# A change to a kernel

A Trainium2 kernel in Tile for eight cores. Each change is traced through the code before it is run; then its result is given, and at the end why.

## The inputs

From the reference program:

~~~python
kernel_name = 'mk_vit_tower_d1_tok_img256_4c2545'
~~~

The reference program's inputs, by name, type and shape, before any split over the cores:

~~~text
x: bfloat16 [16, 3, 512, 512]
L0_tok_W: bfloat16 [256, 768]
L0_tok_b: bfloat16 [256]
L0_attn_w_qkv: bfloat16 [256, 768]
L0_attn_w_out: bfloat16 [256, 256]
L0_attn_b_out: bfloat16 [256]
L0_attn_kan_a: bfloat16 [256]
L0_attn_kan_b: bfloat16 [256]
L0_ffn_sW1: bfloat16 [256, 256]
L0_ffn_sb1: bfloat16 [256]
L0_ffn_sW2: bfloat16 [256, 128]
L0_ffn_sb2: bfloat16 [128]
L0_ffn_sW3: bfloat16 [128, 256]
L0_ffn_sb3: bfloat16 [256]
L0_ffn_eW1: bfloat16 [4, 256, 128]
L0_ffn_eb1: bfloat16 [4, 128]
L0_ffn_eW2: bfloat16 [4, 128, 64]
L0_ffn_eb2: bfloat16 [4, 64]
L0_ffn_eW3: bfloat16 [4, 64, 256]
L0_ffn_eb3: bfloat16 [4, 256]
L0_ffn_gW: bfloat16 [256, 4]
L0_ffn_gb: bfloat16 [4]
~~~

## The kernel

This version passes the check below. Lines that stand in the diff are not repeated here, as marked.

~~~python
# ... lines 1 to 3 stand in the diff
from concourse import bass, mybir
F32 = mybir.dt.float32
BF16 = mybir.dt.bfloat16
F16 = mybir.dt.float16
I16 = mybir.dt.int16
ACTF = mybir.ActivationFunctionType
ALU = mybir.AluOpType
AX = mybir.AxisListType
PSUM = bass.MemoryType.PSUM
NTOK = 1024
# ... lines 14 to 58 stand in the diff
        ident[p, 1, 128 + p] = 1.0
    sel = np.zeros((5, 2, 128), np.float32)
    for e in range(4):
        sel[e, e // 2, (e % 2) * 64:(e % 2) * 64 + 64] = 1.0
    mag = np.full((1, 2, 128), 3072.0, np.float32)
    for p in range(128):
        if (p // 32) % 2 == 0:
# ... lines 66 to 82 stand in the diff
        t = {}
        shapes = dict(ru=F16, rv=F16, rr=BF16, mask=F32, rep=BF16, ident=BF16, sel=BF16, mag=F16)
        for n, d in shapes.items():
            a = cs[n]
            t[n] = C.tile(list(a.shape), d, name="c_" + n)
            nc.gpsimd.dma_start(out=t[n][:], in_=nc.inline_tensor(a, name="tab_" + n)[:, :])
        self.t = t
        self.id3 = t["ident"][:].rearrange("p (t f) -> p t f", t=2)
        self.ones256 = C.tile([128, 128], BF16, name="ones256")
        nc.vector.memset(self.ones256[:], 1.0 / 256.0)
        self.ones32 = C.tile([128, 32], BF16, name="ones32")
        nc.vector.memset(self.ones32[:], 1.0)
        self.onesr = C.tile([1, 128], BF16, name="onesr")
        nc.vector.memset(self.onesr[:], 1.0)
        self.row4096 = C.tile([1, 512], F16, name="row4096")
        nc.vector.memset(self.row4096[:], 4096.0)
        self.epst = C.tile([128, 1], F32, name="epst")
        nc.vector.memset(self.epst[:], EPS)
        self.lncs = C.tile([128, 1], F32, name="lncs")
        nc.vector.memset(self.lncs[:], float(np.log(CSC / WSC)))
        def vec(name, pat, shape, **kw):
            b = C.tile(shape, BF16, name="b_" + name)
            nc.gpsimd.dma_start(out=b[:], in_=pat)
            f = C.tile(shape, F32, name="f_" + name)
            nc.gpsimd.tensor_copy(f[:], b[:])
            return f
        with nc.allow_non_contiguous_dma("small bias vectors"):
            self.tokb = vec("tokb", ins["L0_tok_b"][:].rearrange("(t p) -> p t", p=128), [128, 2])
            self.bout = vec("bout", ins["L0_attn_b_out"][:].rearrange("(t p) -> p t", p=128), [128, 2])
            self.sb1 = vec("sb1", ins["L0_ffn_sb1"][:].rearrange("(t p) -> p t", p=128), [128, 2])
            self.sb2 = vec("sb2", ins["L0_ffn_sb2"][:].rearrange("(t p) -> p t", p=128), [128, 1])
            self.eb1 = vec("eb1", ins["L0_ffn_eb1"][:, :].rearrange("e p -> p e"), [128, 4])
            self.eb2 = vec("eb2", ins["L0_ffn_eb2"][:, :].rearrange("(r e) f -> (e f) r", e=2), [128, 2])
        self.wt = C.tile([128, 16, 2, 128], BF16, name="wt")
        with self.tc.sbuf_pool(name="wtmp", bufs=1) as W:
            wn = W.tile([128, 2, 768], BF16, name="wn")
            nc.sync.dma_start(out=wn[:], in_=ins["L0_tok_W"][:, :].rearrange("(t p) k -> p t k", p=128))
            w2 = W.tile([128, 2, 16, 128], BF16, name="w2")
            nc.gpsimd.memset(w2[:], 0.0)
            for et in range(2):
                src = wn[:, et, :].rearrange("p (r x) -> p x r", x=16)
                nc.vector.tensor_copy(w2[:, et, :, 0:48], src)
                nc.gpsimd.tensor_copy(w2[:, et, :, 64:112], src)
            idn = self.id3[:, 0, 0:128]
            for q in range(4):
                ps = self.pd()
                pb = ps[:].bitcast(BF16).rearrange("p (x t f) -> p x t f", x=4, t=2)
                for x in range(4):
                    for et in range(2):
                        nc.tensor.transpose(pb[:, x, et, :], w2[:, et, 4 * q + x, :], idn)
                nc.vector.tensor_copy(self.wt[:, 4 * q:4 * q + 4, :, :], pb)
            wq = W.tile([128, 2, 768], BF16, name="wq")
            nc.sync.dma_start(out=wq[:], in_=ins["L0_attn_w_qkv"][:, :].rearrange("(t p) k -> p t k", p=128))
            self.wqd = C.tile([128, 2, 4, 2, 2, 32], F16, name="wqd")
            self.wkd = C.tile([128, 2, 4, 2, 2, 32], F16, name="wkd")
            self.wk = C.tile([128, 2, 256], F16, name="wk")
            self.wv = C.tile([128, 2, 256], F16, name="wv")
            for et in range(2):
                nc.vector.tensor_scalar_mul(self.wk[:, et, :], wq[:, et, 256:512], WSC)
                nc.vector.tensor_scalar_mul(self.wv[:, et, :], wq[:, et, 512:768], WSC)
                for m in range(2):
                    for dst, off in ((self.wqd, 0), (self.wkd, 256)):
                        nc.vector.tensor_scalar_mul(
                            dst[:, et, :, :, m, :].rearrange("p h j d -> p (h j) d"),
                            wq[:, et, off:off + 256].rearrange("p (h d) -> p h d", d=32), WSC)
        def wload(name, pat, shape):
            b = C.tile(shape, BF16, name="w_" + name)
            nc.gpsimd.dma_start(out=b[:], in_=pat)
            return b
        self.wo = wload("wo", ins["L0_attn_w_out"][:, :].rearrange("(t p) k -> p t k", p=128), [128, 2, 256])
        self.sw1 = wload("sw1", ins["L0_ffn_sW1"][:, :].rearrange("(t p) k -> p t k", p=128), [128, 2, 256])
        self.sw2 = wload("sw2", ins["L0_ffn_sW2"][:, :].rearrange("(t p) k -> p t k", p=128), [128, 2, 128])
        self.sw3 = wload("sw3", ins["L0_ffn_sW3"][:, :], [128, 256])
        self.ew1 = C.tile([128, 4, 2, 128], BF16, name="ew1")
        self.ew2 = C.tile([128, 4, 64], BF16, name="ew2")
        self.ew3 = C.tile([128, 2, 256], BF16, name="ew3")
        for e in range(4):
            nc.gpsimd.dma_start(out=self.ew1[:, e, :, :], in_=ins["L0_ffn_eW1"][e, :, :].rearrange("(t p) k -> p t k", p=128))
            nc.gpsimd.dma_start(out=self.ew2[:, e, :], in_=ins["L0_ffn_eW2"][e, :, :])
            nc.gpsimd.dma_start(out=self.ew3[64 * (e % 2):64 * (e % 2) + 64, e // 2, :], in_=ins["L0_ffn_eW3"][e, :, :])
        self.gw = wload("gw", ins["L0_ffn_gW"][:, :].rearrange("(t p) k -> p t k", p=128), [128, 2, 4])
        self.gb = wload("gb", ins["L0_ffn_gb"][:].rearrange("(o k) -> o k", o=1), [1, 4])
        self.b3 = C.tile([5, 256], BF16, name="b3")
        nc.gpsimd.dma_start(out=self.b3[0:4, :], in_=ins["L0_ffn_eb3"][:, :])
        nc.gpsimd.dma_start(out=self.b3[4:5, :], in_=ins["L0_ffn_sb3"][:].rearrange("(o k) -> o k", o=1))
        self.kan_weights()
# ... lines 169 to 187 stand in the diff
                        n = tA + tB + tC
                        x = 1 if n % 2 == 0 else 0
# ... lines 190 to 211 stand in the diff
        nc = self.nc
        xt = self.xt[b]
        for et in range(2):
            ps = [self.pd(), self.pd()]
            for px in range(16):
                for half in range(2):
                    r = slice(64 * half, 64 * half + 48)
                    nc.tensor.matmul(ps[half][:].rearrange("p (n w) -> p n w", n=16),
# ... lines 220 to 277 stand in the diff
                kt = 2 * p2 + i
# ... lines 279 to 290 stand in the diff
                hp = 2 * hp2 + i
                o = pc[:, CW * i:CW * i + CW]
                for et in range(2):
# ... lines 294 to 467 stand in the diff
                ts_ = slice(128 * n, 128 * n + 128)
                o = ps[:, 256 * i:256 * i + 256]
                nc.tensor.matmul(o, lhsT=s2[:, ts_], rhs=self.sw3[:], start=True, stop=False)
# ... lines 471 to 522 stand in the diff
        tc, nc = self.tc, self.nc
        grp = [list(range(8))]
# ... lines 525 to 531 stand in the diff
                eng = nc.sync if r % 2 == 0 else nc.scalar
                eng.dma_start(out=self.out[2 * r + b, :, :].rearrange("(n p) e -> p n e", p=128),
                              in_=every[r, :, :].rearrange("p (n e) -> p n e", n=8))
def body(tc, ins, out, dev=False):
    K(tc, ins, out, dev).run()
def kernel(tc, ins, outs):
    body(tc, ins, outs[0])
~~~

## The check

Each version is built for the chip and then run in the instruction-level simulator with its race detector on. The run must end, and the outputs must be finite and agree with the reference within bounds. A version can fail by a data race, a semaphore race, a deadlock, NaN or inf, wrong values, a read of memory that it has not written, or a refusal by the build. The simulator fills memory that was never written with NaN and refuses most reads of bytes that still belong to an earlier tile. Tile gives a tile its slot at its first write; tiles of one tag take their slots in the order in which the code first writes them, while other ready work may be reordered; a deadlock over slots is found when the kernel is built.

## Change 1, to the kernel above

~~~diff
--- before.py
+++ after.py
@@ -1,3 +1,5 @@
+import itertools
+from collections import deque
 import numpy as np
 import ml_dtypes
 import concourse.tile as tile
@@ -14,45 +16,41 @@
 CW = 512
 CSC = 65536.0 / (4.0 * np.pi)
 WSC = 16.0
-MR = 1.5 * 2.0**23 * 1024.0
+MR = 1.5 * 2.0**23 * 2048.0
 SINSC = float(2.0 * np.pi / 65536.0 * (1.0 - 1e-6))
 PSC = 32.0 ** -0.5
 EPS = 1e-5
 def input_shard_spec():
     return {"x": (("core_a", "core_b", "hbm"), None, None, None)}
 def _consts():
-    ru = np.zeros((128, 128), np.float32)
-    rv = np.zeros((128, 2, 64), np.float32)
+    ru = np.zeros((128, 2, 128), np.float32)
+    rv = np.zeros((128, 64), np.float32)
     for j in range(4):
         for g in range(8):
-            for u in range(16):
-                tA, i = divmod(u, 8)
-                c = g * 16 + u
-                ru[32 * j + g, c] = 33.0
-                ru[32 * j + 8 + g, c] = 33.0 + 64.0 * i
-            for v in range(16):
-                tB, bq = divmod(v, 8)
-                c = (g % 4) * 16 + v
-                rv[32 * j + g, g // 4, c] = 2.0 + 4.0 * bq
-                rv[32 * j + 8 + g, g // 4, c] = 2.0 + 4.0 * bq
+            for u in range(32):
+                c = (g % 4) * 32 + u
+                ru[32 * j + g, g // 4, c] = 17.0
+                ru[32 * j + 8 + g, g // 4, c] = 17.0 + 32.0 * (u % 16)
+            for v in range(8):
+                c = g * 8 + v
+                rv[32 * j + g, c] = 2.0 + 4.0 * (v % 4)
+                rv[32 * j + 8 + g, c] = 2.0 + 4.0 * (v % 4)
         for c in range(128):
-            ru[32 * j + 16, c] = 3076.0 if (c % 16) < 8 else 3072.0
+            ru[32 * j + 16, :, c] = 3076.0 if (c % 32) < 16 else 3072.0
         for c in range(64):
-            rv[32 * j + 16, :, c] = 3076.0 if (c % 16) < 8 else 3072.0
-    rr = np.zeros((128, 2, 2, 32), np.float32)
+            rv[32 * j + 16, c] = 3076.0 if (c % 8) < 4 else 3072.0
+    rr = np.zeros((128, 2, 32), np.float32)
     for p in range(128):
-        sp, g4 = p // 64, (p % 64) // 16
         for s in range(2):
-            for i in range(2):
-                rr[p, s, i, 8 * (2 * s + sp) + 4 * i + g4] = 1.0
-    mask = np.zeros((128, 4, 16), np.float32)
+            rr[p, s, 16 * s + p // 8] = 1.0
+    mask = np.zeros((128, 4, 8), np.float32)
     for p in range(128):
-        mask[p, (p // 16) % 4, :] = 1.0
-    rep = np.zeros((8, 2, 128), np.float32)
-    for i in range(8):
+        mask[p, p // 32, :] = 1.0
+    rep = np.zeros((16, 2, 128), np.float32)
+    for i in range(16):
         for t in range(2):
-            for g in range(8):
-                rep[i, t, g * 16 + t * 8 + i] = 1.0
+            for g in range(4):
+                rep[i, t, g * 32 + t * 16 + i] = 1.0
     ident = np.zeros((128, 2, 256), np.float32)
     for p in range(128):
         ident[p, 0, p] = 1.0
@@ -66,17 +64,22 @@
             mag[0, 1, p] = 3076.0
     h = np.float16
     bf = ml_dtypes.bfloat16
-    return dict(ru=ru.astype(h), rv=rv.reshape(128, 128).astype(h), rr=rr.reshape(128, 128).astype(bf),
-                mask=mask.reshape(128, 64).astype(np.float32), rep=rep.reshape(8, 256).astype(bf),
-                ident=ident.reshape(128, 512).astype(bf), sel=sel.reshape(5, 256).astype(bf),
-                mag=mag.reshape(1, 256).astype(h))
+    return dict(ident=ident.reshape(128, 512).astype(bf), mag=mag.reshape(1, 256).astype(h),
+                ru=ru.reshape(128, 256).astype(h), rv=rv.astype(h), rr=rr.reshape(128, 64).astype(bf),
+                mask=mask.reshape(128, 32).astype(np.float32), rep=rep.reshape(16, 256).astype(bf),
+                sel=sel.reshape(5, 256).astype(bf))
 class K:
     def __init__(self, tc, ins, out, dev):
         self.tc, self.nc, self.ins, self.out, self.dev = tc, tc.nc, ins, out, dev
+        self.lag = deque()
     def pa(self):
         return self.psa.tile([128, 1024], F32, name="pa")
     def pd(self):
         return self.psd.tile([128, 512], F32, name="pd")
+    def pump(self, n=1):
+        for _ in range(n):
+            if self.lag:
+                self.lag.popleft()()
     def setup(self):
         nc, ins, C = self.nc, self.ins, self.const
         cs = _consts()
@@ -169,19 +172,19 @@
     def kan_weights(self):
         nc, ins, C = self.nc, self.ins, self.const
         with self.tc.sbuf_pool(name="ktmp", bufs=1) as W:
-            ab = W.tile([8, 2, 16, 2], BF16, name="ab")
+            ab = W.tile([16, 2, 8, 2], BF16, name="ab")
             for n, k in enumerate(("L0_attn_kan_a", "L0_attn_kan_b")):
-                nc.sync.dma_start(out=ab[:, n, :, :].rearrange("p q r -> p (q r)"),
-                                  in_=ins[k][:].rearrange("(i w) -> i w", i=8))
-            fr = W.tile([8, 2, 2, 16], F32, name="fr")
+                nc.gpsimd.dma_start(out=ab[:, n, :, :].rearrange("p q r -> p (q r)"),
+                                    in_=ins[k][:].rearrange("(i w) -> i w", i=16))
+            fr = W.tile([16, 2, 2, 8], F32, name="fr")
             nc.vector.tensor_tensor(fr[:, 0, :, :], ab[:, :, :, 1], ab[:, :, :, 0], ALU.add)
             nc.vector.tensor_tensor(fr[:, 1, :, :], ab[:, :, :, 1], ab[:, :, :, 0], ALU.subtract)
-            fq = W.tile([8, 2, 2, 2, 8], F32, name="fq")
-            for b in range(8):
-                hi, lo = fr[:, :, :, 8 + b], fr[:, :, :, 7 - b]
+            fq = W.tile([16, 2, 2, 2, 4], F32, name="fq")
+            for b in range(4):
+                hi, lo = fr[:, :, :, 4 + b], fr[:, :, :, 3 - b]
                 nc.vector.tensor_tensor(fq[:, :, 0, :, b], hi, lo, ALU.add)
                 nc.vector.tensor_tensor(fq[:, :, 1, :, b], hi, lo, ALU.subtract)
-            gc = W.tile([8, 2, 2, 2, 8], BF16, name="gc")
+            gc = W.tile([16, 2, 2, 2, 4], BF16, name="gc")
             for tA in range(2):
                 for tC in range(2):
                     for tB in range(2):
@@ -190,22 +193,22 @@
                         nc.vector.tensor_scalar_mul(gc[:, tA, tC, tB, :], fq[:, tC, tB, x, :], 1.0 if n < 2 else -1.0)
             ps = self.pd()
             for tA in range(2):
-                nc.tensor.matmul(ps[:, 0:32], lhsT=self.t["rep"][:, 128 * tA:128 * tA + 128],
+                nc.tensor.matmul(ps[:, 0:16], lhsT=self.t["rep"][:, 128 * tA:128 * tA + 128],
                                  rhs=gc[:, tA, :, :, :].rearrange("p c b q -> p (c b q)"),
                                  start=(tA == 0), stop=(tA == 1))
-            self.wT = C.tile([128, 2, 64], BF16, name="wT")
+            self.wT = C.tile([128, 2, 32], BF16, name="wT")
             mk = self.t["mask"][:].rearrange("p (g v) -> p g v", g=4)
             for m in range(2):
-                src = ps[:, 16 * m:16 * m + 16].rearrange("p (o v) -> p o v", o=1).to_broadcast([128, 4, 16])
+                src = ps[:, 8 * m:8 * m + 8].rearrange("p (o v) -> p o v", o=1).to_broadcast([128, 4, 8])
                 nc.vector.tensor_tensor(self.wT[:, m, :].rearrange("p (g v) -> p g v", g=4), mk, src, ALU.mult)
     def load_x(self, b):
         nc = self.nc
-        xt = self.xp.tile([128, 16, 512], BF16, name="xt")
+        xt = self.big.tile([128, 16, 512], BF16, name="big")
         x = self.ins["x"]
         for half in range(2):
             for c in range(3):
                 src = x[b, c, 256 * half:256 * half + 256, :].rearrange("(n y) w -> y n w", y=16)
-                eng = nc.sync if (c % 2 == 0) else nc.scalar
+                eng = nc.scalar if (half == 1 and b == 0) else nc.sync
                 eng.dma_start(out=xt[64 * half + 16 * c:64 * half + 16 * c + 16, :, :], in_=src)
         self.xt[b] = xt
     def embed(self, b):
@@ -220,58 +223,88 @@
                                      lhsT=self.wt[r, px, et, :],
                                      rhs=xt[r, :, :].rearrange("p n (w x) -> p n w x", x=16)[:, :, :, px],
                                      start=(px == 0), stop=(px == 15))
+                if px % 4 == 3:
+                    yield
             for half in range(2):
                 sl = slice(CW * half, CW * half + CW)
                 nc.vector.tensor_scalar_add(self.h[b][:, et, sl], ps[half][:], self.tokb[:, et:et + 1])
-    def ln(self, b, c, bias, cdt):
+        yield
+    def ln(self, h, hb, n, bias, fast):
+        nc, wk = self.nc, self.work
+        nc.gpsimd.tensor_copy(hb, h)
+        yield
+        pm = self.pd()
+        for et in range(2):
+            nc.tensor.matmul(pm[:, 0:n], lhsT=self.ones256[:], rhs=hb[:, et, :], start=(et == 0), stop=(et == 1))
+        hc = wk.tile([128, 2, CW], F32, name="hc")
+        sq = wk.tile([128, 2, CW], BF16, name="sq")
+        for et in range(2):
+            nc.vector.tensor_tensor(hc[:, et, 0:n], h[:, et, :], pm[:, 0:n], ALU.subtract)
+            if fast:
+                nc.scalar.activation(sq[:, et, 0:n], hc[:, et, 0:n], ACTF.Square)
+            else:
+                nc.vector.tensor_tensor(sq[:, et, 0:n], hc[:, et, 0:n], hc[:, et, 0:n], ALU.mult)
+        for _ in range(3):
+            yield
+        pv = self.pd()
+        for et in range(2):
+            nc.tensor.matmul(pv[:, 0:n], lhsT=self.ones256[:], rhs=sq[:, et, 0:n], start=(et == 0), stop=(et == 1))
+        yield
+        lv = wk.tile([128, CW], F32, name="lv")
+        nc.scalar.activation(lv[:, 0:n], pv[:, 0:n], ACTF.Ln, bias=self.epst[:])
+        rs = wk.tile([128, CW], F32, name="rs")
+        if bias is None:
+            nc.scalar.activation(rs[:, 0:n], lv[:, 0:n], ACTF.Exp, scale=-0.5)
+        else:
+            nc.scalar.activation(rs[:, 0:n], lv[:, 0:n], ACTF.Exp, scale=-0.5, bias=bias[:])
+        yield
+        self.lnout = hc, rs
+    def ln1(self, b, c, fast):
         nc, wk = self.nc, self.work
         sl = slice(CW * c, CW * c + CW)
-        h = self.h[b][:, :, sl]
-        hb = self.hb[b][:, :, sl]
-        nc.gpsimd.tensor_copy(hb, h)
-        pm = self.pd()
+        hb = wk.tile([128, 2, CW], BF16, name="hb")
+        yield from self.ln(self.h[b][:, :, sl], hb[:], CW, self.lncs, fast)
+        hc, rs = self.lnout
+        xn = wk.tile([128, 2, CW], F16, name="xn", bufs=2)
         for et in range(2):
-            nc.tensor.matmul(pm[:], lhsT=self.ones256[:], rhs=self.hb[b][:, et, sl], start=(et == 0), stop=(et == 1))
-        hc = wk.tile([128, 2, CW], cdt, name="hc")
-        for et in range(2):
-            nc.vector.tensor_tensor(hc[:, et, :], self.h[b][:, et, sl], pm[:], ALU.subtract)
-        sq = wk.tile([128, 2, CW], BF16, name="sq")
-        nc.scalar.activation(sq[:], hc[:], ACTF.Square)
-        pv = self.pa()
-        for et in range(2):
-            nc.tensor.matmul(pv[:, 0:CW], lhsT=self.ones256[:], rhs=sq[:, et, :], start=(et == 0), stop=(et == 1))
-        lv = wk.tile([128, CW], F32, name="lv")
-        nc.scalar.activation(lv[:], pv[:, 0:CW], ACTF.Ln, bias=self.epst[:])
-        rs = wk.tile([128, CW], F32, name="rs")
-        if bias is None:
-            nc.scalar.activation(rs[:], lv[:], ACTF.Exp, scale=-0.5)
-        else:
-            nc.scalar.activation(rs[:], lv[:], ACTF.Exp, scale=-0.5, bias=bias[:])
-        return hc, rs
-    def qkv(self, b, c):
+            nc.vector.tensor_tensor(xn[:, et, :], hc[:, et, :], rs[:], ALU.mult)
+        self.xn[b, c] = xn
+        yield
+    def kproj(self, b, c, fast):
         nc, wk = self.nc, self.work
         sl = slice(CW * c, CW * c + CW)
-        hc, rs = self.ln(b, c, self.lncs, F32)
-        xn = wk.tile([128, 2, CW], F16, name="xn")
-        for et in range(2):
-            nc.vector.tensor_tensor(xn[:, et, :], hc[:, et, :], rs[:], ALU.mult)
+        xn = self.xn[b, c]
+        engs = [nc.sync, nc.gpsimd, nc.scalar] if fast else [nc.sync]
+        n = 0
         for t in range(2):
             ps = self.pd()
             for et in range(2):
                 nc.tensor.matmul(ps[:], lhsT=self.wk[:, et, 128 * t:128 * t + 128], rhs=xn[:, et, :], start=(et == 0), stop=False)
             nc.tensor.matmul(ps[:], lhsT=self.t["mag"][:, 0:128], rhs=self.row4096[:], start=False, stop=True)
             y = ps[:].bitcast(I16).rearrange("p (n s) -> p n s", s=2)[:, :, 0]
-            hi = wk.tile([128, CW], F16, name="hi")
-            lo = wk.tile([128, CW], F16, name="lo")
+            hi = wk.tile([128, CW], F16, name="hi", bufs=2)
+            lo = wk.tile([128, CW], F16, name="lo", bufs=2)
             nc.vector.tensor_scalar(hi[:], y, MR, MR, ALU.add, ALU.subtract)
             nc.vector.tensor_tensor(lo[:], y, hi[:], ALU.subtract)
-            ys = self.ys[b][t]
-            for s in range(4):
-                for j in range(4):
-                    eng = nc.sync if (j % 2 == 0) else nc.gpsimd
-                    src = slice(32 * j + 8 * s, 32 * j + 8 * s + 8)
-                    eng.dma_start(out=ys[32 * j:32 * j + 8, s, sl], in_=hi[src, :])
-                    eng.dma_start(out=ys[32 * j + 8:32 * j + 16, s, sl], in_=lo[src, :])
+            ys = self.ys[t]
+            for hp in range(2):
+                for s in range(4):
+                    for j in (2 * hp, 2 * hp + 1):
+                        src = slice(32 * j + 8 * s, 32 * j + 8 * s + 8)
+                        for x, q in ((0, hi), (1, lo)):
+                            engs[n % len(engs)].dma_start(out=ys[32 * j + 8 * x:32 * j + 8 * x + 8, s, sl], in_=q[src, :])
+                            n += 1
+            yield
+    def qv(self, b, c, fast):
+        nc = self.nc
+        sl = slice(CW * c, CW * c + CW)
+        xn = self.xn[b, c]
+        for hp in range(4):
+            ps = self.pd()
+            for et in range(2):
+                nc.tensor.matmul(ps[:], lhsT=self.wqd[:, et, hp, :, :, :].rearrange("p j m d -> p (j m d)"), rhs=xn[:, et, :], start=(et == 0), stop=(et == 1))
+            nc.vector.tensor_scalar_mul(self.qT[b][:, hp, sl], ps[:], 1.0 / CSC)
+            yield
         for p2 in range(2):
             ps = self.pd()
             for i in range(2):
@@ -279,12 +312,12 @@
                 for et in range(2):
                     nc.tensor.matmul(ps[:, 256 * i:256 * i + 256], lhsT=xn[:, et, 128 * kt:128 * kt + 128],
                                      rhs=self.wv[:, et, :], start=(et == 0), stop=(et == 1))
-            nc.scalar.mul(self.vt[b][:, 4 * c + 2 * p2:4 * c + 2 * p2 + 2, :], ps[:].rearrange("p (i f) -> p i f", i=2), 1.0 / CSC)
-        for hp in range(4):
-            ps = self.pd()
-            for et in range(2):
-                nc.tensor.matmul(ps[:], lhsT=self.wqd[:, et, hp, :, :, :].rearrange("p j m d -> p (j m d)"), rhs=xn[:, et, :], start=(et == 0), stop=(et == 1))
-            nc.vector.tensor_scalar_mul(self.qT[b][:, hp, sl], ps[:], 1.0 / CSC)
+            nc.vector.tensor_scalar_mul(self.vt[b][:, 4 * c + 2 * p2:4 * c + 2 * p2 + 2, :], ps[:].rearrange("p (i f) -> p i f", i=2), 1.0 / CSC)
+            yield
+    def mc(self, b, c):
+        nc = self.nc
+        sl = slice(CW * c, CW * c + CW)
+        xn = self.xn[b, c]
         for hp2 in range(2):
             pc = self.pa()
             for i in range(2):
@@ -294,174 +327,224 @@
                     nc.tensor.matmul(o, lhsT=self.wkd[:, et, hp, :, :, :].rearrange("p j m d -> p (j m d)"), rhs=xn[:, et, :], start=(et == 0), stop=False)
                 nc.tensor.matmul(o, lhsT=self.t["mag"][:, 128:256], rhs=self.row4096[:], start=False, stop=True)
             y = pc[:].bitcast(I16).rearrange("p (h n s) -> p h n s", h=2, s=2)[:, :, :, 0]
-            nc.scalar.activation(self.mc[b][:, 2 * hp2:2 * hp2 + 2, sl], y, ACTF.Sin, scale=SINSC)
-    def kan(self, b, hp, c):
+            nc.scalar.activation(self.kT[b][:, 2 * hp2:2 * hp2 + 2, sl], y, ACTF.Sin, scale=SINSC)
+            self.pump()
+            yield
+    def sin_tile(self, pp, name, bufs):
+        o = self.uvp.tile([128, 2, CW], BF16, name=name, bufs=bufs)
+        y = pp[:].bitcast(I16).rearrange("p (h n s) -> p h n s", h=2, s=2)[:, :, :, 0]
+        self.nc.scalar.activation(o[:], y, ACTF.Sin, scale=SINSC)
+        return o
+    def kan(self, b):
         nc = self.nc
-        t, j0 = hp // 2, 2 * (hp % 2)
-        sl = slice(CW * c, CW * c + CW)
-        ys = self.ys[b][t]
-        rv = self.t["rv"][:].rearrange("p (i f) -> p i f", i=2)
-        rr = self.t["rr"][:].rearrange("p (s i f) -> p s i f", s=2, i=2)
-        uv = {}
-        for s in range(2):
-            for kind in range(2):
-                pp = [self.pa(), self.pa()]
+        ru = self.t["ru"][:].rearrange("p (k f) -> p k f", k=2)
+        rv = self.t["rv"]
+        rr = self.t["rr"][:].rearrange("p (s f) -> p s f", s=2)
+        def T(P, st, g, jj, m):
+            v, u = st["v"], st["u"]
+            Tt = self.pd()
+            for sp in range(2):
                 for k in range(2):
+                    q = 64 * sp + 32 * k
+                    nc.tensor.matmul(Tt[q:q + 32, :], lhsT=self.wT[:, m, :], rhs=u[sp, k][:, jj, :],
+                                     start=True, stop=True, tile_position=(0, q))
+            z = self.zp.tile([128, CW], BF16, name="z")
+            nc.vector.tensor_tensor(z[:], Tt[:], v[:, jj, :], ALU.mult)
+            st["z", jj, m] = z
+        def R(blk, st, g, hp, sl):
+            if g == 0:
+                blk["P"] = self.pd()
+            P = blk["P"]
+            for jj in range(2):
+                for m in range(2):
+                    q = 32 * (2 * jj + m)
+                    nc.tensor.matmul(P[q:q + 32, :], lhsT=rr[:, g, :], rhs=st["z", jj, m][:],
+                                     start=(g == 0), stop=(g == 1), tile_position=(0, q), skip_group_check=True)
+            if g == 1:
+                nc.vector.tensor_tensor(self.kT[b][:, hp, sl], P[:], self.kT[b][:, hp, sl], ALU.mult)
+        for c in range(2):
+            sl = slice(CW * c, CW * c + CW)
+            for hp in range(4):
+                t, j0 = hp // 2, 2 * (hp % 2)
+                ys = self.ys[t]
+                blk = {}
+                for g in range(2):
+                    st = {"u": {}}
+                    for x in range(5):
+                        pp = self.pa()
+                        for jj in range(2):
+                            r = slice(32 * (j0 + jj), 32 * (j0 + jj) + 32)
+                            o = pp[:, CW * jj:CW * jj + CW]
+                            if x == 0:
+                                for sp in range(2):
+                                    nc.tensor.matmul(pp[64 * sp:64 * sp + 64, CW * jj:CW * jj + CW], lhsT=rv[r, :],
+                                                     rhs=ys[r, 2 * g + sp, sl], start=True, stop=True, tile_position=(r.start, 64 * sp))
+                            else:
+                                sp, k = divmod(x - 1, 2)
+                                nc.tensor.matmul(o, lhsT=ru[r, k, :], rhs=ys[r, 2 * g + sp, sl], start=True, stop=True,
+                                                 tile_position=(r.start, 0))
+                        if x == 0:
+                            st["v"] = self.sin_tile(pp, "vb", 3)
+                        else:
+                            st["u"][sp, k] = self.sin_tile(pp, "ub", 9)
+                        self.pump()
+                        yield
                     for jj in range(2):
-                        j = j0 + jj
-                        r = slice(32 * j, 32 * j + 32)
-                        if kind == 0:
-                            nc.tensor.matmul(pp[jj][:, CW * k:CW * k + CW], lhsT=self.t["ru"][r, :],
-                                             rhs=ys[r, 2 * s + k, sl], start=True, stop=True, tile_position=(32 * j, 0))
-                        else:
-                            for sp in range(2):
-                                nc.tensor.matmul(pp[jj][64 * sp:64 * sp + 64, CW * k:CW * k + CW], lhsT=rv[r, k, :],
-                                                 rhs=ys[r, 2 * s + sp, sl], start=True, stop=True, tile_position=(32 * j, 64 * sp))
-                for jj in range(2):
-                    o = self.uvp.tile([128, 2, CW], BF16, name="ub" if kind == 0 else "vb")
-                    y = pp[jj][:].bitcast(I16).rearrange("p (h n s) -> p h n s", h=2, s=2)[:, :, :, 0]
-                    nc.scalar.activation(o[:], y, ACTF.Sin, scale=SINSC)
-                    uv[s, jj, kind] = o
-        P = self.psp.tile([128, CW], F32, name="pp")
-        for s in range(2):
-            for jj in range(2):
-                u, v = uv[s, jj, 0], uv[s, jj, 1]
-                for i in range(2):
-                    for m in range(2):
-                        T = self.pd()
-                        r = slice(64 * i, 64 * i + 64)
-                        for sp in range(2):
-                            nc.tensor.matmul(T[64 * sp:64 * sp + 64, :], lhsT=self.wT[r, m, :], rhs=u[r, sp, :],
-                                             start=True, stop=True, tile_position=(64 * i, 64 * sp))
-                        z = self.zp.tile([128, CW], BF16, name="z")
-                        nc.vector.tensor_tensor(z[:], T[:], v[:, i, :], ALU.mult)
-                        q = 32 * (2 * jj + m)
-                        nc.tensor.matmul(P[q:q + 32, :], lhsT=rr[:, s, i, :], rhs=z[:],
-                                         start=(s == 0 and i == 0), stop=(s == 1 and i == 1), tile_position=(0, q),
-                                         skip_group_check=True)
-        nc.vector.tensor_tensor(self.kT[b][:, hp, sl], P[:], self.mc[b][:, hp, sl], ALU.mult)
-    def attn(self, b, t, qc):
+                        for m in range(2):
+                            self.lag.append(lambda st=st, g=g, jj=jj, m=m: T(None, st, g, jj, m))
+                    self.lag.append(lambda blk=blk, st=st, g=g, hp=hp, sl=sl: R(blk, st, g, hp, sl))
+    def attn(self, b):
         nc = self.nc
-        qs = slice(256 * qc, 256 * qc + 256)
-        av = self.psv.tile([128, 512], F32, name="av")
-        for kt in range(8):
-            ks = slice(128 * kt, 128 * kt + 128)
-            S = self.pa()
-            for hl in range(2):
-                for jj in range(2):
-                    r = slice(64 * jj, 64 * jj + 64)
-                    nc.tensor.matmul(S[:, 512 * jj + 256 * hl:512 * jj + 256 * hl + 256],
-                                     lhsT=self.kT[b][r, 2 * t + hl, ks], rhs=self.qT[b][r, 2 * t + hl, qs],
-                                     start=True, stop=True, tile_position=(64 * jj, 0))
-            p = self.ptp.tile([128, 2, 2, 256], BF16, name="pt")
-            nc.scalar.activation(p[:].rearrange("p j h q -> p (j h q)"), S[:], ACTF.Exp, scale=PSC)
+        def AV(blk, p, kt, t):
+            if kt == 0:
+                blk["av"] = self.pd()
+            av = blk["av"]
             for hl in range(2):
                 for jj in range(2):
                     j = 2 * hl + jj
                     h = 4 * t + j
-                    o = slice(32 * j, 32 * j + 32)
-                    nc.tensor.matmul(av[o, 0:256], lhsT=self.vt[b][:, kt, 32 * h:32 * h + 32], rhs=p[:, jj, hl, :],
+                    nc.tensor.matmul(av[32 * j:32 * j + 32, 0:256], lhsT=self.vt[b][:, kt, 32 * h:32 * h + 32], rhs=p[:, jj, hl, :],
                                      start=(kt == 0), stop=(kt == 7), tile_position=(0, 32 * j), skip_group_check=True)
             for hl in range(2):
                 for jj in range(2):
                     j = 2 * hl + jj
-                    o = slice(32 * j, 32 * j + 32)
-                    nc.tensor.matmul(av[o, 256:512], lhsT=self.ones32[:], rhs=p[:, jj, hl, :],
+                    nc.tensor.matmul(av[32 * j:32 * j + 32, 256:512], lhsT=self.ones32[:], rhs=p[:, jj, hl, :],
                                      start=False, stop=(kt == 7), tile_position=(0, 32 * j), skip_group_check=True)
-        wk = self.work
-        lg = wk.tile([128, 256], F32, name="lg")
-        nc.scalar.activation(lg[:], av[:, 256:512], ACTF.Ln)
-        rc = wk.tile([128, 256], F32, name="rc")
-        nc.scalar.activation(rc[:], lg[:], ACTF.Exp, scale=-1.0)
-        nc.vector.tensor_tensor(self.oT[b][:, t, qs], av[:, 0:256], rc[:], ALU.mult)
-    def ffn(self, b, c):
+            if kt == 7:
+                rc = self.work.tile([128, 256], F32, name="rc")
+                nc.vector.reciprocal(rc[:], av[:, 256:512])
+                nc.vector.tensor_tensor(self.oT[b][:, t, blk["qs"]], av[:, 0:256], rc[:], ALU.mult)
+        for qc in range(4):
+            qs = slice(256 * qc, 256 * qc + 256)
+            for t in range(2):
+                blk = {"qs": qs}
+                for kt in range(8):
+                    ks = slice(128 * kt, 128 * kt + 128)
+                    S = self.pa()
+                    for hl in range(2):
+                        for jj in range(2):
+                            r = slice(64 * jj, 64 * jj + 64)
+                            nc.tensor.matmul(S[:, 512 * jj + 256 * hl:512 * jj + 256 * hl + 256],
+                                             lhsT=self.kT[b][r, 2 * t + hl, ks], rhs=self.qT[b][r, 2 * t + hl, qs],
+                                             start=True, stop=True, tile_position=(64 * jj, 0))
+                    p = self.ptp.tile([128, 2, 2, 256], BF16, name="pt")
+                    nc.scalar.activation(p[:].rearrange("p j h q -> p (j h q)"), S[:], ACTF.Exp, scale=PSC)
+                    self.pump()
+                    self.lag.append(lambda blk=blk, p=p, kt=kt, t=t: AV(blk, p, kt, t))
+                    yield
+    def ffn(self, b, off, N, fast=False):
         nc, wk = self.nc, self.work
-        sl = slice(CW * c, CW * c + CW)
+        nt = N // 128
+        sl = slice(off, off + N)
+        h2 = wk.tile([128, 2, CW], F32, name="h2")
+        hb2 = wk.tile([128, 2, CW], BF16, name="hb2", bufs=2)
         for et in range(2):
             ps = self.pd()
             for t in range(2):
-                nc.tensor.matmul(ps[:], lhsT=self.wo[:, t, 128 * et:128 * et + 128], rhs=self.oT[b][:, t, sl], start=(t == 0), stop=(t == 1))
-            nc.vector.scalar_tensor_tensor(self.h[b][:, et, sl], ps[:], self.bout[:, et:et + 1], self.h[b][:, et, sl], ALU.add, ALU.add)
-        hc, rs = self.ln(b, c, None, F32)
-        xn = wk.tile([128, 2, CW], BF16, name="xn2")
+                nc.tensor.matmul(ps[:, 0:N], lhsT=self.wo[:, t, 128 * et:128 * et + 128], rhs=self.oT[b][:, t, sl], start=(t == 0), stop=(t == 1))
+            nc.vector.scalar_tensor_tensor(h2[:, et, 0:N], ps[:, 0:N], self.bout[:, et:et + 1], self.h[b][:, et, sl], ALU.add, ALU.add)
+        yield
+        yield from self.ln(h2[:, :, 0:N], hb2[:, :, 0:N], N, None, fast)
+        hc, rs = self.lnout
+        xn = wk.tile([128, 2, CW], BF16, name="xn2", bufs=2)
         for et in range(2):
-            nc.vector.tensor_tensor(xn[:, et, :], hc[:, et, :], rs[:], ALU.mult)
+            nc.vector.tensor_tensor(xn[:, et, 0:N], hc[:, et, 0:N], rs[:, 0:N], ALU.mult)
+        yield
+        yield
         pg = self.pd()
-        g3 = pg[:, 0:16].rearrange("p (n e) -> p n e", n=4)
-        for n in range(4):
+        g3 = pg[:, 0:4 * nt].rearrange("p (n e) -> p n e", n=nt)
+        for n in range(nt):
             for et in range(2):
                 nc.tensor.matmul(g3[:, n, :], lhsT=xn[:, et, 128 * n:128 * n + 128], rhs=self.gw[:, et, :], start=(et == 0), stop=False)
             nc.tensor.matmul(g3[:, n, :], lhsT=self.onesr[:], rhs=self.gb[:], start=False, stop=True)
+        yield
         V = nc.vector
         def small(name, shape, d=F32):
             return wk.tile(shape, d, name=name)
         def bc(a):
-            return a[:].rearrange("p (n o) -> p n o", o=1).to_broadcast([128, 4, 4])
-        mx = small("mx", [128, 4])
+            return a[:].rearrange("p (n o) -> p n o", o=1).to_broadcast([128, nt, 4])
+        mx = small("mx", [128, nt])
         V.tensor_reduce(mx[:], g3, AX.X, ALU.max)
-        ex = small("ex", [128, 4, 4])
+        ex = small("ex", [128, nt, 4])
         V.tensor_tensor(ex[:], g3, bc(mx), ALU.subtract)
+        yield
         nc.scalar.activation(ex[:], ex[:], ACTF.Exp)
-        sm = small("sm", [128, 4])
+        sm = small("sm", [128, nt])
         V.tensor_reduce(sm[:], ex[:], AX.X, ALU.add)
         V.reciprocal(sm[:], sm[:])
-        pr = small("pr", [128, 4, 4])
+        pr = small("pr", [128, nt, 4])
         V.tensor_tensor(pr[:], ex[:], bc(sm), ALU.mult)
-        cnt = small("cnt", [128, 4, 4])
+        cnt = small("cnt", [128, nt, 4])
         V.memset(cnt[:], 0.0)
-        cmpt = small("cmpt", [128, 4, 4])
+        cmpt = small("cmpt", [128, nt, 4])
         for e in range(4):
             pe = pr[:, :, e:e + 1]
             if e > 0:
-                V.tensor_tensor(cmpt[:, :, 0:e], pe.to_broadcast([128, 4, e]), pr[:, :, 0:e], ALU.is_gt)
+                V.tensor_tensor(cmpt[:, :, 0:e], pe.to_broadcast([128, nt, e]), pr[:, :, 0:e], ALU.is_gt)
             V.memset(cmpt[:, :, e:e + 1], 0.0)
             if e < 3:
-                V.tensor_tensor(cmpt[:, :, e + 1:4], pe.to_broadcast([128, 4, 3 - e]), pr[:, :, e + 1:4], ALU.is_ge)
+                V.tensor_tensor(cmpt[:, :, e + 1:4], pe.to_broadcast([128, nt, 3 - e]), pr[:, :, e + 1:4], ALU.is_ge)
             V.tensor_tensor(cnt[:], cnt[:], cmpt[:], ALU.add)
         V.tensor_scalar(cnt[:], cnt[:], 1.5, None, ALU.is_lt)
         V.tensor_reduce(mx[:], pr[:], AX.X, ALU.max)
         V.tensor_tensor(pr[:], pr[:], bc(mx), ALU.subtract)
+        yield
+        yield
         nc.scalar.activation(pr[:], pr[:], ACTF.Exp)
+        yield "PRE"
         V.tensor_tensor(pr[:], pr[:], cnt[:], ALU.mult)
         V.tensor_reduce(sm[:], pr[:], AX.X, ALU.add)
         V.reciprocal(sm[:], sm[:])
-        wt = small("wtt", [128, 4, 5], BF16)
+        wt = small("wtt", [128, nt, 5], BF16)
         V.memset(wt[:], 1.0)
         V.tensor_tensor(wt[:, :, 0:4], pr[:], bc(sm), ALU.mult)
+        yield
         pt = self.pd()
         ptb = pt[:].bitcast(BF16)
-        for n in range(4):
+        for n in range(nt):
             nc.tensor.transpose(ptb[0:5, 128 * n:128 * n + 128], wt[:, n, :], self.id3[:, 0, 0:128])
         wT = small("wTt", [5, CW], BF16)
-        V.tensor_copy(wT[:], ptb[0:5, 0:CW])
+        V.tensor_copy(wT[:, 0:N], ptb[0:5, 0:N])
+        yield
         s1 = wk.tile([128, 2, CW], BF16, name="s1")
         for q in range(2):
             ps = self.pd()
             for et in range(2):
-                nc.tensor.matmul(ps[:], lhsT=self.sw1[:, et, 128 * q:128 * q + 128], rhs=xn[:, et, :], start=(et == 0), stop=(et == 1))
-            V.tensor_scalar(s1[:, q, :], ps[:], self.sb1[:, q:q + 1], 0.0, ALU.add, ALU.max)
+                nc.tensor.matmul(ps[:, 0:N], lhsT=self.sw1[:, et, 128 * q:128 * q + 128], rhs=xn[:, et, 0:N], start=(et == 0), stop=(et == 1))
+            V.tensor_scalar(s1[:, q, 0:N], ps[:, 0:N], self.sb1[:, q:q + 1], 0.0, ALU.add, ALU.max)
+            yield
+        e1s = []
+        for e in range(4):
+            pe1 = self.pd()
+            for et in range(2):
+                nc.tensor.matmul(pe1[:, 0:N], lhsT=self.ew1[:, e, et, :], rhs=xn[:, et, 0:N], start=(et == 0), stop=(et == 1))
+            e1 = wk.tile([128, CW], BF16, name="e1", bufs=4)
+            if fast:
+                nc.scalar.activation(e1[:, 0:N], pe1[:, 0:N], ACTF.Relu, bias=self.eb1[:, e:e + 1])
+            else:
+                V.tensor_scalar(e1[:, 0:N], pe1[:, 0:N], self.eb1[:, e:e + 1], 0.0, ALU.add, ALU.max)
+            e1s.append(e1)
+            yield
         s2 = wk.tile([128, CW], BF16, name="s2")
         ps = self.pd()
         for q in range(2):
-            nc.tensor.matmul(ps[:], lhsT=self.sw2[:, q, :], rhs=s1[:, q, :], start=(q == 0), stop=(q == 1))
-        V.tensor_scalar(s2[:], ps[:], self.sb2[:, 0:1], 0.0, ALU.add, ALU.max)
+            nc.tensor.matmul(ps[:, 0:N], lhsT=self.sw2[:, q, :], rhs=s1[:, q, 0:N], start=(q == 0), stop=(q == 1))
+        V.tensor_scalar(s2[:, 0:N], ps[:, 0:N], self.sb2[:, 0:1], 0.0, ALU.add, ALU.max)
+        yield
         g2 = wk.tile([128, 2, CW], BF16, name="g2")
         for r in range(2):
-            pe2 = self.pa()
+            pe2 = self.pd()
             for q in range(2):
                 e = 2 * r + q
-                pe1 = self.pa()
-                for et in range(2):
-                    nc.tensor.matmul(pe1[:, 0:CW], lhsT=self.ew1[:, e, et, :], rhs=xn[:, et, :], start=(et == 0), stop=(et == 1))
-                e1 = wk.tile([128, CW], BF16, name="e1")
-                nc.scalar.activation(e1[:], pe1[:, 0:CW], ACTF.Relu, bias=self.eb1[:, e:e + 1])
-                nc.tensor.matmul(pe2[64 * q:64 * q + 64, 0:CW], lhsT=self.ew2[:, e, :], rhs=e1[:], start=True, stop=True, tile_position=(0, 64 * q))
+                nc.tensor.matmul(pe2[64 * q:64 * q + 64, 0:N], lhsT=self.ew2[:, e, :], rhs=e1s[e][:, 0:N], start=True, stop=True, tile_position=(0, 64 * q))
             e2 = wk.tile([128, CW], BF16, name="e2")
-            nc.scalar.activation(e2[:], pe2[:, 0:CW], ACTF.Relu, bias=self.eb2[:, r:r + 1])
+            V.tensor_scalar(e2[:, 0:N], pe2[:, 0:N], self.eb2[:, r:r + 1], 0.0, ALU.add, ALU.max)
             pw = self.pd()
-            nc.tensor.matmul(pw[:], lhsT=self.t["sel"][:, 128 * r:128 * r + 128], rhs=wT[:], start=True, stop=True)
-            V.tensor_tensor(g2[:, r, :], pw[:], e2[:], ALU.mult)
-        for n2 in range(2):
+            nc.tensor.matmul(pw[:, 0:N], lhsT=self.t["sel"][:, 128 * r:128 * r + 128], rhs=wT[:, 0:N], start=True, stop=True)
+            V.tensor_tensor(g2[:, r, 0:N], pw[:, 0:N], e2[:, 0:N], ALU.mult)
+            yield
+        yield
+        for n2 in range(nt // 2):
             ps = self.pd()
             for i in range(2):
                 n = 2 * n2 + i
@@ -471,52 +554,89 @@
                 for r in range(2):
                     nc.tensor.matmul(o, lhsT=g2[:, r, ts_], rhs=self.ew3[:, r, :], start=False, stop=False)
                 for et in range(2):
-                    nc.tensor.matmul(o, lhsT=self.hb[b][:, et, CW * c + 128 * n:CW * c + 128 * n + 128], rhs=self.id3[:, et, :], start=False, stop=False)
+                    nc.tensor.matmul(o, lhsT=hb2[:, et, ts_], rhs=self.id3[:, et, :], start=False, stop=False)
                 nc.tensor.matmul(o, lhsT=wT[:, ts_], rhs=self.b3[:], start=False, stop=True)
-            nc.scalar.copy(self.res[b][:, 4 * c + 2 * n2:4 * c + 2 * n2 + 2, :], ps[:].rearrange("p (i f) -> p i f", i=2))
+            r0 = off // 128 + 2 * n2
+            dst = self.res[b][:, r0:r0 + 2, :]
+            if fast:
+                nc.scalar.copy(dst, ps[:].rearrange("p (i f) -> p i f", i=2))
+            else:
+                V.tensor_copy(dst, ps[:].rearrange("p (i f) -> p i f", i=2))
+            yield
+    def drive(self, main, fillers, rate):
+        acc, n = 0.0, 0
+        pending = list(fillers)
+        for _ in main:
+            n += 1
+            acc += rate
+            while acc >= 1.0:
+                acc -= 1.0
+                for f in pending:
+                    if f[0] <= n:
+                        try:
+                            next(f[1])
+                        except StopIteration:
+                            pending.remove(f)
+                        break
+        for f in pending:
+            for _ in f[1]:
+                pass
+    def until(self, gen, mark):
+        for x in gen:
+            yield
+            if x == mark:
+                return
+    def flush(self):
+        while self.lag:
+            self.pump()
     def run(self):
         tc, nc = self.tc, self.nc
         P = lambda n, b: tc.sbuf_pool(name=n, bufs=b)
         Q = lambda n, b: tc.psum_pool(name=n, bufs=b)
-        with (P("const", 1) as self.const, P("pers", 1) as pers,
-              Q("psa", 2) as self.psa, Q("psd", 2) as self.psd, Q("psp", 1) as self.psp, Q("psv", 1) as self.psv):
-            self.xt = {}
-            mk = lambda n, s, d: [pers.tile(s, d, name=f"{n}{b}") for b in range(2)]
-            self.h = mk("h", [128, 2, NTOK], F32)
-            self.hb = mk("hb", [128, 2, NTOK], BF16)
-            self.qT = mk("qT", [128, 4, NTOK], BF16)
-            self.kT = mk("kT", [128, 4, NTOK], BF16)
-            self.mc = self.kT
-            self.vt = mk("vt", [128, 8, 256], BF16)
-            self.oT = mk("oT", [128, 2, NTOK], BF16)
-            self.res = mk("res", [128, 8, 256], BF16)
-            self.ys = [[pers.tile([128, 4, NTOK], F16, name=f"ys{b}{t}") for t in range(2)] for b in range(2)]
-            with P("xp", 2) as self.xp:
-                self.load_x(0)
-                self.setup()
-                self.load_x(1)
-                for b in range(2):
-                    for t in range(2):
-                        nc.gpsimd.memset(self.ys[b][t][:], 4096.0)
-                for b in range(2):
-                    self.embed(b)
-            with P("work", 1) as self.work:
-                for b in range(2):
-                    for c in range(2):
-                        self.qkv(b, c)
-                with P("uvpX", 6) as self.uvp, P("zp", 4) as self.zp, P("ptp", 3) as self.ptp:
-                    for b in range(2):
-                        for hp in range(4):
-                            for c in range(2):
-                                self.kan(b, hp, c)
-                        for qc in range(4):
-                            for t in range(2):
-                                self.attn(b, t, qc)
-                        for c in range(2):
-                            self.ffn(b, c)
+        with (P("const", 1) as self.const, P("pers", 1) as pers, P("big", 2) as self.big,
+              Q("psa", 2) as self.psa, Q("psd", 4) as self.psd):
+            self.xt, self.xn = {}, {}
+            t8 = lambda n: pers.tile([128, 4, NTOK], BF16, name=n)
+            self.h = [pers.tile([128, 2, NTOK], F32, name=f"h{b}") for b in range(2)]
+            self.vt = [pers.tile([128, 8, 256], BF16, name=f"vt{b}") for b in range(2)]
+            self.ys = [pers.tile([128, 4, NTOK], F16, name=f"ys{t}") for t in range(2)]
+            nc.scalar.preload_act_table_set("natural_log_exp_and_others") if hasattr(nc.scalar, "preload_act_table_set") else None
+            self.load_x(0)
+            self.setup()
+            self.load_x(1)
+            for t in range(2):
+                nc.gpsimd.memset(self.ys[t][:], 4096.0)
+            self.qT, self.kT = [t8("qT0"), None], [t8("kT0"), None]
+            with (P("work", 1) as self.work, P("uvp", 1) as self.uvp, P("zp", 8) as self.zp, P("ptp", 3) as self.ptp,
+                  tc.manual_schedule(engines={mybir.EngineType.PE, mybir.EngineType.Activation})):
+                run = lambda *gs: [None for g in gs for _ in g]
+                ch = itertools.chain
+                run(self.embed(0))
+                qk = self.big.tile([128, 16, 512], BF16, name="big")
+                qk = qk[:].rearrange("p (i h) (n) -> p i (h n)", i=2).rearrange("p i (h n) -> p i h n", h=4)
+                self.qT[1], self.kT[1] = qk[:, 0, :, :], qk[:, 1, :, :]
+                a, b = self.ln1(0, 0, True), self.ln1(0, 1, True)
+                run(a)
+                run(b)
+                run(self.kproj(0, 0, True), self.kproj(0, 1, False))
+                self.drive(ch(self.mc(0, 0), self.mc(0, 1), self.kan(0)),
+                           [(2, self.qv(0, 0, False)), (2, self.qv(0, 1, False)), (3, self.embed(1))], 0.5)
+                orr = self.big.tile([128, 16, 512], BF16, name="big")
+                orr = orr[:].rearrange("p (i h) (n) -> p i (h n)", i=4)
+                self.oT = [orr[:, i, :].rearrange("p (t n) -> p t n", t=2) for i in range(2)]
+                self.res = [orr[:, 2 + i, :].rearrange("p (n f) -> p n f", n=8) for i in range(2)]
+                f00 = self.ffn(0, 0, 512)
+                self.drive(self.attn(0),
+                           [(1, ch(self.ln1(1, 0, False), self.kproj(1, 0, False), self.qv(1, 0, False),
+                                   self.ln1(1, 1, False), self.kproj(1, 1, False), self.qv(1, 1, False))),
+                            (36, self.until(f00, "PRE"))], 0.8)
+                self.drive(ch(self.mc(1, 0), self.mc(1, 1), self.kan(1)), [(4, f00)], 0.5)
+                self.drive(self.attn(1), [(6, self.ffn(0, 512, 512)), (36, self.ffn(1, 0, 512))], 0.8)
+                self.flush()
+                run(self.ffn(1, 512, 512, True))
             if self.dev:
                 for b in range(2):
-                    nc.sync.dma_start(out=self.out[b, :, :].rearrange("(n p) e -> p n e", p=128), in_=self.res[b][:])
+                    nc.sync.dma_start(out=self.out[b, :, :].rearrange("(n p) e -> p n e", p=128), in_=self.res[b])
             else:
                 self.gather(pers)
     def gather(self, pers):
@@ -525,7 +645,7 @@
         for b in range(2):
             every = nc.dram_tensor(f"every{b}", [8, 128, 8 * 256], BF16)
             mine = nc.dram_tensor(f"mine{b}", [128, 8 * 256], BF16)
-            nc.sync.dma_start(out=mine[:, :], in_=self.res[b][:].rearrange("p n e -> p (n e)"))
+            nc.sync.dma_start(out=mine[:, :], in_=self.res[b].rearrange("p n e -> p (n e)"))
             from concourse.kernels.custom_comms.mesh import tile_mesh_allgather_device
             tile_mesh_allgather_device(tc, every[:, :, :], mine[:, :], replica_groups=grp)
             for r in range(8):
~~~

### Trace

1. Hunks in diff order.
 - Imports of `itertools` and `deque`; `MR` doubled.
 - `_consts` reshapes `ru`, `rv`, `rr`, `mask`, `rep`.
 - `K` gains `self.lag` and `pump`.
 - `kan_weights` uses 16 rows instead of 8; `wT` becomes [128,2,32].
 - `load_x` uses tag `big`; `embed`, `ln`, `ln1`, `kproj`, `qv`, `mc`, `kan`, `attn` and `ffn` become generators.
 - `kan` and `attn` defer PE work as closures in `self.lag`.
 - `ffn` takes `off`, `N` and puts e1/e2 in `psd`.
 - `run` has pools `psa` 2, `psd` 4, `big` 2, `zp` 8, `ptp` 3, `uvp` (ub 9, vb 3), under `tc.manual_schedule(engines={PE, Activation})`.
 - `gather` reads `self.res[b]` as an access pattern.

2. PSUM. A `pa` tile is 1024 fp32, two banks; two slots make 4 banks. `psd` takes 4. The sum is 8, the eight banks of 2 KiB that the Trainium skill gives in its PSUM page. It fits exactly.

3. SBUF, per partition in KiB: const about 27; pers 16 + 8 + 16 + 16 = 56; `big` 2 × 16 = 32; work about 43; `uvp` 12 × 2 = 24; `zp` 8; `ptp` 3 × 2 = 6. About 196 of the roughly 208 usable. More than 5 KiB remains.

4. Constants and shapes. `ab` is [16,2,8,2], filled with 16 rows of 16 values. `hi, lo = fr[..., 4 + b], fr[..., 3 - b]` covers b 0..3 over 8. `gc` gives 2·2·4 = 16 columns, matching `ps[:, 0:16]`, and `8 * m` picks tC = m. `wT` has 4·8 = 32 columns, the width of `Tt[q:q + 32, :]`. `rv` has 8 groups of 8 = 64 columns, matching the 64 output partitions. `rep` puts u index `t * 16 + i` at `g * 32`, consistent with `ru`. Each k handles four groups, so k and sp select the 32-row block of `Tt`, as `rv` orders v (g * 8, 64 per sp). `rr` maps row p to 16s + p // 8, consistent with that. No shape mismatch appears.

5. Row tiles sharing a bank? In `kan`, jj = 0 and 1 use different row tiles but write `CW * jj`, separate banks. In `attn`, jj writes at `512 * jj`, separate banks. In `embed`, the halves use separate `pd` tiles. Closed.

6. `big` slots. xt0 and xt1 hold both. `qk` is first written by `qv(1,0)` and `orr` by the first kt = 7 AV, both during `attn(0)`. By then `embed(0)` has run, and `drive` drains `embed(1)` in the kan phase. Both slots can be freed. `self.qT[1]` and `oT` views: 8·512 = 4·1024 and 4·512 = 2·1024. Closed.

7. `psd` during `kan(0)`. `blk["P"]` is held from R at g = 0 to R at g = 1, `embed` holds two across yields, and T needs one: four. `drive` breaks after the first eligible filler, so only one filler is open. Slots come from a free pool, so holding P does not block a fixed rotation. Closed.

8. `uvp` and `zp`. Per g there are 4 `ub` and 1 `vb`. The five closures of g are pumped during the five x trips of g + 1. Live `ub` reaches 8 of 9, `vb` 2 of 3, z at most 4 before R, of 8. Closed for kan.

9. Lag length entering `attn(0)`. `mc(0,0)` and `mc(0,1)` pump an empty deque. The first g pumps nothing and appends 4 T and 1 R. Every later g pumps five and appends five. At the end of `kan(0)` five closures remain: T, T, T, T, R for c = 1, hp = 3. `drive` does not pump and `flush` is called only before the last ffn, so `attn(0)` starts with a lag of 5.

10. Does `attn` read `kT` hp 3 too early? R is pumped at step 5; t = 1 starts at step 9. Closed. Does f00 read `oT[0]` before it is written? The AV of step 32 runs at step 37. The chained filler needs 2·15 yields plus an end, 31 calls at rate 0.8, so f00 starts near step 40. Closed.

11. Does `ptp` with 3 slots carry that lag? Each step writes S, then `nc.scalar.activation(p[:]...)`, then `self.pump()`, then `self.lag.append(... AV ...)`. One closure leaves and one enters, so the length stays 5. Steps 1 to 5 pump T, T, T, T, R. AV of step 1 is pumped only at step 6, after S6 and exp6. Slots: p1, p2, p3 take the three slots. exp4 must write p4, which needs a slot whose last reader is done, and the earliest such reader is AV1.

12. Can AV1 run before exp4? PE's traced order is S4, T, S5, R, S6, AV1, with fillers between. `psa` has two slots: S4 holds B and S5 takes A once exp3 has read S3. S6 needs B, held by S4 until exp4 reads it. So exp4 waits for AV1, AV1 stands behind S6 on PE, and S6 waits for exp4. With PE and Activation kept in traced order by `tc.manual_schedule(engines={mybir.EngineType.PE, mybir.EngineType.Activation})`, this is a closed cycle, and fillers pump nothing that would release p1. Only if the scheduler could hoist AV1 ahead of S6 would it open: p1 and `vt` would be ready. The name and the engine set of that context indicate that it fixes the order; its body is not printed.

13. The other places. `ys` for b = 1 is rewritten in `attn(0)` after `kan(0)` has issued all its readers, none of them in the lag. `xn` with 2 slots is free by then, since `qv(0,*)` and `mc(0,*)` precede. f00 is paused at "PRE" with no `pd` held, and `until` does not close it. All three close.

14. Weighing. Space, banks, shapes and row tiles close. The one fault is the slot cycle among `pt`, `psa` and the PE order at the fourth to sixth step of `attn(0)`. It does not depend on timing once the order is fixed, and the build looks for slot deadlocks. The forecast is a deadlock over slots found at build time; the residual doubt is how strictly the manual schedule holds PE's order.

Verdict before the run: it deadlocks (chance of passing: 16 in 100).

### Result

The version deadlocked.

~~~text
concourse.bass_interp.DeadlockException: Deadlock detected!
Tile cnt_4457 (needed by I-4458, InstMemset from kernel.py::478) is waiting for a slot of tag 'cnt' (without tag= or offset=, a tile's tag is its name) of pool 'work' (bufs=1); all of that tag's slots are held by cnt_2837.
Tile cmpt_4459 (needed by I-4460, InstMemset from kernel.py::484) is waiting for a slot of tag 'cmpt' (without tag= or offset=, a tile's tag is its name) of pool 'work' (bufs=1); all of that tag's slots are held by cmpt_2839.
Tile wtt_4545 (needed by I-4546, InstMemset from kernel.py::499) is waiting for a slot of tag 'wtt' (without tag= or offset=, a tile's tag is its name) of pool 'work' (bufs=1); all of that tag's slots are held by wtt_3079.
Tile pt_1756 (needed by I-1757, InstActivation from kernel.py::431) is waiting for a slot of tag 'pt' (without tag= or offset=, a tile's tag is its name) of pool 'ptp' (bufs=3); all of that tag's slots are held by pt_1703, pt_1717, pt_1733.
Tile pa_1777 (needed by I-1778, InstMatmult from kernel.py::427) is waiting for a slot of tag 'pa' (without tag= or offset=, a tile's tag is its name) of pool 'psa' (bufs=2); all of that tag's slots are held by pa_1751, pa_1765.
If the tiles on a line above must be live at the same time, raise bufs= for their tag or give some of them another tag.
Core 0, ins I-1771, InstActivation from kernel.py::431 deadlocked waiting for instruction I-1757, InstActivation from kernel.py::431 to start in instruction I-1771
Core 0, ins I-1779, InstMatmult from kernel.py::427 deadlocked waiting for instruction I-1778, InstMatmult from kernel.py::427 to start in instruction I-1779
Core 0, ins I-1780, InstMatmult from kernel.py::427 deadlocked waiting for instruction I-1779, InstMatmult from kernel.py::427 to start in instruction I-1780
Core 0, ins I-1783, InstActivation from kernel.py::431 deadlocked waiting for instruction I-1778, InstMatmult from kernel.py::427 to complete in instruction I-1783
[cut]
~~~

## Trying a fix

Steps 11 and 12 found this: pt_1756 is p4, held off by p1 to p3 (pt_1703, pt_1717, pt_1733); pa_1777 is S6, held off by S4 and S5 (pa_1751, pa_1765). The cnt, cmpt and wtt lines are later ffn tiles waiting behind that cycle.

~~~diff
--- before.py
+++ after.py
@@ -608,5 +608,5 @@
                 nc.gpsimd.memset(self.ys[t][:], 4096.0)
             self.qT, self.kT = [t8("qT0"), None], [t8("kT0"), None]
-            with (P("work", 1) as self.work, P("uvp", 1) as self.uvp, P("zp", 8) as self.zp, P("ptp", 3) as self.ptp,
+            with (P("work", 1) as self.work, P("uvp", 1) as self.uvp, P("zp", 8) as self.zp, P("ptp", 6) as self.ptp,
                   tc.manual_schedule(engines={mybir.EngineType.PE, mybir.EngineType.Activation})):
                 run = lambda *gs: [None for g in gs for _ in g]
~~~

With a lag of five, exp of step k runs before AV of step k - 5, so six pt tiles are live. With six slots exp7 waits only for AV1, which stands before S7, and attn(1) has the same lag. The pool grows by 6 KiB to a total near 203 of about 208. Remaining risks are that space total, a hidden cycle over psd slots, and values that no run has yet shown. Chance of passing: 77 in 100.

The patched version passed the check.

The run confirms that the slot cycle was the only thing that failed the check and that the `cnt`, `cmpt` and `wtt` waits went with it; the patched version was not run on a chip. The patch cures the fault and keeps the lag, at the cost of 6 KiB per partition. Six live tiles is the count in traced order; no run shows that six is the least number of slots that avoids the cycle. "exp7 waits only for AV1" holds for slots: exp7 also reads S7. Draining `self.lag` faster in `attn` is another place to mend.

## Why change 1 failed

The rule comes from the message and the code: with PE and Activation each held in order by `tc.manual_schedule`, a slot's last reader must be issued before any work on its own engine that depends on the slot's next writer. Before the change, `attn` traced its AV matmuls in the same `kt` iteration as the exp that wrote `p`, and no manual schedule held PE and Activation in order; in traced order no later S stood ahead of an earlier AV, so three `pt` slots were enough.

On a chip. The build stops while the instructions are being ordered, so no program exists and nothing reaches a chip.

The trace in hindsight. The forecast was right. Steps 9, 11 and 12 decided it and hold. Step 8 counts one `ub` too many: the fourth T of g is pumped in the x = 3 trip of g + 1, before the fourth `ub` of g + 1 is written, so live `ub` reaches 7 in issue order, not 8; its closure stands.

Step 12 rested on the unprinted body of `tc.manual_schedule`. The result settles that doubt: PE and Activation instructions wait for earlier ones of their engine to start, and the first `pt` is still held, so AV1 was not hoisted. The patched version, which differs only in the slot count of `ptp`, leaves the closures on space, banks, `psd`, `big` and shapes without a contrary sign in the simulator.

To carry over. When a change defers consumers through a queue under a fixed engine order, count the entries left over from the previous phase and check that the last reader of each slot of a rotating tag is issued before any work on the reader's own engine that depends on the write reusing that slot.
